# A change to a kernel

A Trainium2 kernel in raw Bass. Each change is traced through the code before it is run; then its result is given, and at the end why.

## The inputs

From the reference program:

~~~python
kernel_name = 'mk_conv_preact_d4_conv_nchw2048_r4_3a6150'
~~~

The reference program's inputs, by name, type and shape:

~~~text
x: float32 [4, 512, 16, 16]
L0_conv_w1: float32 [64, 512]
L0_conv_b1: float32 [64]
L0_conv_w2: float32 [64, 512]
L0_conv_b2: float32 [64]
L0_conv_w3: float32 [512, 512]
L0_conv_b3: float32 [512]
L0_conv_alpha: float32 [1]
L1_conv_conv_w: float32 [512, 512, 1, 9]
L1_conv_conv_b: float32 [512]
L1_conv_prelu_a: float32 []
L2_conv_w1: float32 [64, 512]
L2_conv_b1: float32 [64]
L2_conv_w2: float32 [64, 512]
L2_conv_b2: float32 [64]
L2_conv_w3: float32 [512, 512]
L2_conv_b3: float32 [512]
L2_conv_alpha: float32 [1]
L3_conv_W: float32 [512, 512, 9, 1]
L3_conv_b: float32 [512]
~~~

## The kernel

This version passes the check below. Parts that the changes do not touch are left out, as marked.

~~~python
from contextlib import ExitStack
import concourse.bass as bass
from concourse import mybir
from concourse.alu_op_type import AluOpType as ALU
F32 = mybir.dt.float32
BF16 = mybir.dt.bfloat16
ACT = mybir.ActivationFunctionType
AX_X = mybir.AxisListType.X
P = 128
N = 4
C = 512
K = C // P
T = 16
POS = T * T
PC = POS // P
D = C // 8
G = 32
CG = C // G
COLS = N * T
NC = N * K
EPS = 1e-5
B12_0, B3_0, AL_0, CB_1, PA_1, B12_2, B3_2, AL_2, CB_3, NPAR = 0, 1, 5, 6, 10, 11, 12, 16, 17, 21
SETS = 2
WARM_LOADS, WARM_MEANS, WARM_VARS, WARM_STATS = 12, 3, 16, 28
PARTS = 3
PAIR = 2
PHASES = [(0, (0,), 0), (0, (0,), 1), (0, (1,), 0), (0, (2,), 0), (0, (1,), 1),
          (1, (0,), 0), (1, (1,), 0), (1, (2,), 0), (0, (2,), 1), (1, (0, 1, 2), 1)]
class NormSems:
    def __init__(self, sem, l):
        self.stats = sem(f"stats_ready{l}")
        self.mean = sem(f"mean_summed{l}")
        self.vadd = sem(f"set_variances_ready{l}")
        self.var = sem(f"var_summed{l}")
        self.gvar = sem(f"gvar_ready{l}")
        self.rstd = sem(f"rstd_ready{l}")
        self.neg = sem(f"mean_negated{l}")
        self.done = sem(f"norm_ready{l}")
class AttentionSems:
    def __init__(self, sem, l):
        self.xn_ready = sem(f"xn_ready{l}")
        self.xnT_mm = sem(f"xnT_mm{l}")
        self.xnT_copied = sem(f"xnT_copied{l}")
        self.e_mm = sem(f"e_mm{l}")
        self.e_ready = sem(f"e_ready{l}")
        self.a_mm = sem(f"a_mm{l}")
        self.r_ready = sem(f"r_ready{l}")
        self.s_mm = sem(f"s_mm{l}")
        self.nmx_ready = sem(f"nmx_ready{l}")
        self.exp_done = sem(f"exp_done{l}")
        self.p_ready = sem(f"p_ready{l}")
        self.pt_mm = sem(f"pt_mm{l}")
        self.pt_copied = sem(f"pt_copied{l}")
        self.o_mm = sem(f"o_mm{l}")
        self.rx_done = sem(f"rx_done{l}")
        self.x_done = sem(f"x_done{l}")
        self.chain = sem(f"softmax_chain{l}")
class ScanSems:
    def __init__(self, sem, l):
        pairs = range(K // PAIR)
        self.w = sem(f"weight_parts_ready{l}")
        self.first = sem(f"first_state{l}")
        self.bias = sem(f"input_bias{l}")
        self.inb = [sem(f"inputs_ready{l}_{n}") for n in range(N)]
        self.y = [sem(f"products_done{l}_{u}") for u in pairs]
        self.terms = [sem(f"low_lin_ready{l}_{u}") for u in pairs]
        self.rest = [sem(f"state_rest_ready{l}_{u}") for u in pairs]
        self.state = [sem(f"state_ready{l}_{u}") for u in pairs]
        self.parts = [sem(f"state_parts_ready{l}_{u}") for u in pairs]
        self.taken = sem(f"state_taken{l}")
def preact_stack(nc, a):
    with ExitStack() as ctx:
        def sb(name, shape, dt=F32):
            return ctx.enter_context(nc.sbuf_tensor(name, shape, dt))
        def sem(name):
            return ctx.enter_context(nc.semaphore(name))
        bank = [ctx.enter_context(nc.psum_tensor(f"bank{b}", [P, 512], F32)) for b in range(8)]
        x0 = sb("x0", [P, N, K, POS])
        par = sb("par", [P, NPAR])
# ... lines 80 to 88 left out
        svar = sb("svar", [P, NC, SETS])
        dev = sb("dev", [P, NC, SETS])
        dev2 = sb("dev2", [P, NC, SETS])
        vadd = sb("vadd", [P, NC, SETS])
        gmean = sb("gmean", [P, NC])
        gvar = sb("gvar", [P, NC])
        mhalf = sb("mhalf", [P, NC])
        rstd = sb("rstd", [P, NC])
        gneg = sb("gneg", [P, NC])
        nmr = sb("nmr", [P, NC])
        zeros = sb("zeros", [P, 512], BF16)
        warm = sb("warm", [P, 1])
        xn = [sb(f"xn{s}", [P, K, POS]) for s in range(2)]
# ... lines 102 to 111 left out
        rx = sb("rx", [P, K, POS])
        state = sb("state", [P, 2, K, COLS])
        inb = sb("inb", [P, T, K, COLS])
        low = sb("low", [P, K, COLS])
        lin = sb("lin", [P, K, COLS])
        rest = sb("rest", [P, K, COLS])
        s_parts = sb("s_parts", [P, 2, PARTS, K, COLS], BF16)
        negb = sb("negb", [P, K])
        bmr = sb("bmr", [P, NC])
        oma = sb("oma", [P, 1])
# ... lines 122 to 127 left out
        s_mhalf = sem("mhalf_set")
        s_warm = sem("warmed_up")
        s_zeros = sem("zeros_set")
        s_out = sem("out_stored")
        norm = [NormSems(sem, l) for l in range(4)]
        att = {l: AttentionSems(sem, l) for l in (0, 2)}
        scan = {l: ScanSems(sem, l) for l in (1, 3)}
        s_dve = sem("vector_chain")
        def image_in(l, n):
            if l == 0:
                return x0[:, n]
            return xw.rearrange("p w k (n h) -> p n k h w", n=N)[:, n]
        def image_out(l, n):
            dst = xw if l == 0 else xh
            return dst.rearrange("p t k (n j) -> p n k t j", n=N)[:, n]
        def norm_rounds(l):
            return [(0, K), (K, NC)] if l == 0 else [(0, NC)]
        def std_rounds(l):
            return [(0, K), (K, NC)] if l in (0, 2) else [(0, NC)]
        def images(engine, image):
            image(0, 0, first=True)
            with engine.Fori(0, (N - 2) // 2) as pair:
                image(pair * 2 + 1, 1)
                image(pair * 2 + 2, 0)
            image(N - 1, 1, last=True)
        block = ctx.enter_context(nc.Block())
        @block.sync
        def _(sp):
            sp.dma_start(x0[:, 0], a["x"][:, 0]).then_inc(s_x[0], 16)
            sp.dma_start(gavg[:], a["gavg"]).then_inc(s_small, 16)
            sp.dma_start(par[:], a["par"]).then_inc(s_small, 16)
            sp.dma_start(ident[:], a["ident"]).then_inc(s_small, 16)
            sp.dma_start(w3[0][:], a["w3_0"]).then_inc(s_w3[0], 16)
            for n in range(1, N):
                sp.dma_start(x0[:, n], a["x"][:, n]).then_inc(s_x[n], 16)
            sp.dma_start(wc[1][:], a["wc1"]).then_inc(s_wc[1], 16)
            sp.dma_start(w12[2][:], a["w12_2"]).then_inc(s_w12[2], 16)
            sp.dma_start(w3[2][:], a["w3_2"]).then_inc(s_w3[2], 16)
            sp.dma_start(wc[3][:], a["wc3"]).then_inc(s_wc[3], 16)
            with sp.Fori(0, T) as i:
                t = i * -1 + (T - 1)
                sp.wait_ge(scan[3].taken, i + T)
                sp.dma_start(a["out"][:, t], xh[:, t]).then_inc(s_out, 16)
            sp.wait_ge(s_out, 16 * T)
        @block.tensor
        def _(pe):
            def keep_warm(count):
                for _ in range(count):
                    nc.tensor.matmul(bank[7][:], zeros[:, 0:P], zeros[:], start=True, stop=True)
            def group_means(l, r):
                s = norm[l]
                c0, c1 = norm_rounds(l)[r]
                pe.wait_ge(s.stats, c1)
                if l == 0:
                    pe.wait_ge(s_small, 48)
                nc.tensor.matmul(bank[4][:, 0:(c1 - c0) * SETS], gavg[:], st[:, c0:c1, :, 1],
                                 start=True, stop=True).then_inc(s.mean, 1)
            def group_variances(l, r):
                s = norm[l]
                c0, c1 = norm_rounds(l)[r]
                pe.wait_ge(s.vadd, r + 1)
                nc.tensor.matmul(bank[5][:, 0:(c1 - c0) * SETS], gavg[:], vadd[:, c0:c1],
                                 start=True, stop=True).then_inc(s.var, 1)
            def attention(l):
                s = att[l]
                pe.wait_ge(s_w12[l], 16)
                def relu_branch(xn_s, m, done):
                    for k in range(K):
                        mm = nc.tensor.matmul(bank[2 + m // 2][:, m % 2 * POS:(m % 2 + 1) * POS],
                                              w3[l][:, k, m * P:(m + 1) * P], xn_s[:, k],
                                              start=(k == 0), stop=(k == K - 1))
                    if done:
                        mm.then_inc(s.a_mm, 1)
                def image(n, h, first=False, last=False):
                    other_norms = l == 0 and first
                    for k in range(K):
                        pe.wait_ge(s.xn_ready, n * K + k + 1)
                        mm = nc.tensor.matmul(bank[1][:, 0:POS], w12[l][:, k], xn[h][:, k],
                                              start=(k == 0), stop=(k == K - 1))
                    mm.then_inc(s.e_mm, 1)
                    for pc in range(PC):
                        for k in range(K):
                            mm = nc.tensor.transpose(bank[6 + pc][:, k * P:(k + 1) * P],
                                                     xn[h][:, k, pc * P:(pc + 1) * P], ident[:])
                        mm.then_inc(s.xnT_mm, 1)
                    if first:
                        pe.wait_ge(s_w3[l], 16)
                    relu_branch(xn[h], 0, False)
                    pe.wait_ge(s.e_ready, (n + 1) * 2)
                    for ic in range(PC):
                        mm = nc.tensor.matmul(bank[0][:, ic * POS:(ic + 1) * POS],
                                              e1[:, ic * P:(ic + 1) * P], e2[:], start=True, stop=True)
                    mm.then_inc(s.s_mm, 1)
                    if other_norms:
                        group_means(0, 1)
                    relu_branch(xn[h], 1, True)
                    if other_norms:
                        group_variances(0, 1)
                    relu_branch(xn[h], 2, False)
                    pe.wait_ge(s.p_ready, (n + 1) * PC)
                    for jc in range(PC):
                        for ic in range(PC):
                            mm = nc.tensor.transpose(bank[1 - jc][:, ic * P:(ic + 1) * P],
                                                     prob[:, ic, jc * P:(jc + 1) * P], ident[:])
                        mm.then_inc(s.pt_mm, 1)
                    relu_branch(xn[h], 3, True)
                    pe.wait_ge(s.xnT_copied, (n + 1) * PC)
                    pe.wait_ge(s.pt_copied, (n + 1) * PC)
                    for m in range(K):
                        for jc in range(PC):
                            mm = nc.tensor.matmul(bank[4 + m // 2][:, m % 2 * POS:(m % 2 + 1) * POS],
                                                  xnT[:, jc, m * P:(m + 1) * P], probT[:, jc],
                                                  start=(jc == 0), stop=(jc == PC - 1))
                        if m % 2:
                            mm.then_inc(s.o_mm, 1)
                        if m == 1:
                            pe.wait_ge(s.r_ready, (n + 1) * K)
                images(pe, image)
            def scan_layer(l):
                s = scan[l]
                pe.wait_ge(s.w, PARTS)
                def step(q, h):
                    seen = set()
                    for j, (u, parts, v) in enumerate(PHASES):
                        first = all(o[2] != v for o in PHASES[:j])
                        final = all(o[2] != v for o in PHASES[j + 1:])
                        todo = [(k, m, wp, part) for m in range(PAIR) for k in range(u * PAIR, (u + 1) * PAIR)
                                for wp in range(PARTS) for part in parts]
                        for n, (k, m, wp, part) in enumerate(todo):
                            if (u, part) not in seen:
                                pe.wait_ge(s.parts[u], q * PARTS + part + 1)
                                seen.add((u, part))
                            c = v * PAIR + m
                            mm = nc.tensor.matmul(
                                bank[(K // PAIR) * h + v][:, m * COLS:(m + 1) * COLS],
                                w_parts[l][:, wp, k, c * P:(c + 1) * P], s_parts[:, h, part, k],
                                start=first and n == 0, stop=final and n == len(todo) - 1, skip_group_check=True)
                        if final:
                            mm.then_inc(s.y[v], 1)
                with pe.Fori(0, T - 1) as i:
                    for h in range(2):
                        step(i * 2 + h, h)
            def first_norm(l, warm):
                group_means(l, 0)
                keep_warm(WARM_MEANS)
                group_variances(l, 0)
                keep_warm(warm)
            pe.wait_ge(s_zeros, 1)
            keep_warm(WARM_LOADS)
            first_norm(0, WARM_VARS)
# ... lines 278 to 286 left out
        def _(act):
            act.dma_start(w12[0][:], a["w12_0"]).then_inc(s_w12[0], 16)
            def attention(l, b12, b3):
                s = att[l]
                def image(n, h, first=False, last=False):
                    act.wait_ge(s.e_mm, n + 1)
                    nc.scalar.activation(e1[:], bank[1][0:D, 0:POS], ACT.Relu,
                                         bias=par[0:D, b12:b12 + 1]).then_inc(s.e_ready, 1)
                    nc.scalar.activation(e2[:], bank[1][D:2 * D, 0:POS], ACT.Relu,
                                         bias=par[D:2 * D, b12:b12 + 1]).then_inc(s.e_ready, 1)
                    act.wait_ge(s.xnT_mm, n * PC + 1)
                    nc.scalar.copy(xnT[:, 0], bank[6][:]).then_inc(s.xnT_copied, 1)
                    act.wait_ge(s.nmx_ready, n + 1)
                    for ic in range(PC):
                        nc.scalar.activation(prob[:, ic], bank[0][:, ic * POS:(ic + 1) * POS], ACT.Exp,
                                             bias=nmx[:, ic:ic + 1], accum_out=rsum[:, ic:ic + 1])\
                            .then_inc(s.exp_done, 1)
                    def normalise_next():
                        act.wait_ge(norm[l].done, 2)
                        for k in range(K):
                            src, dst = image_in(l, n + 1)[:, k], xn[1 - h][:, k]
                            if l == 2:
                                dst = dst.rearrange("p (t j) -> p t j", t=T)
                            c = (n + 1) * K + k
                            nc.scalar.activation(dst, src, ACT.Identity, bias=nmr[:, bass.ds(c, 1)],
                                                 scale=rstd[:, bass.ds(c, 1)]).then_inc(s.xn_ready, 1)
                    late = l == 0 and first
                    for m in range(K):
                        if m == 0:
                            act.wait_ge(s.a_mm, n * 2 + 1)
                        if m == 2:
                            act.wait_ge(s.pt_mm, n * PC + 1)
                            nc.scalar.copy(probT[:, 0], bank[1][:, 0:POS]).then_inc(s.pt_copied, 1)
                            if not last and not late:
                                normalise_next()
                            act.wait_ge(s.a_mm, n * 2 + 2)
                        nc.scalar.activation(rel[:, m], bank[2 + m // 2][:, m % 2 * POS:(m % 2 + 1) * POS],
                                             ACT.Relu, bias=par[:, b3 + m:b3 + m + 1]).then_inc(s.r_ready, 1)
                    if late:
                        normalise_next()
                images(act, image)
            def scan_inputs(l, xr):
                act.wait_ge(scan[l].bias, 1)
                for n in (2, 3):
                    for k in range(K):
                        c = n * K + k
                        nc.scalar.activation(inb[:, 1:, k, n * T:(n + 1) * T], xr[:, 1:, k, n * T:(n + 1) * T],
                                             ACT.Identity, bias=bmr[:, c:c + 1], scale=rstd[:, c:c + 1])\
                            .then_inc(scan[l].inb[n], 1)
            act.wait_ge(s_mhalf, 1)
            nc.scalar.activation(warm[:], mhalf[:, 0:1], ACT.Exp).then_inc(s_warm, 1)
            act.wait_ge(s_small, 48)
            attention(0, B12_0, B3_0)
            scan_inputs(1, xw)
            attention(2, B12_2, B3_2)
            scan_inputs(3, xh)
        @block.vector
        def _(dve):
            chain = [0]
            def link(ins):
                chain[0] += 1
                ins.then_inc(s_dve, 1)
                dve.wait_ge(s_dve, chain[0])
            def image_stats(l, n, src):
                for k in range(K):
                    nc.vector.bn_stats(st[:, n * K + k].rearrange("p a b -> p (a b)"), src[:, k])\
                        .then_inc(norm[l].stats, 1)
            def set_variances(l, r):
                s = norm[l]
                c0, c1 = norm_rounds(l)[r]
                dve.wait_ge(s.stats, c1)
                nc.vector.tensor_scalar(svar[:, c0:c1], st[:, c0:c1, :, 2], SETS / POS, EPS, ALU.mult, ALU.add)\
                    .then_inc(s_dve, 1)
                chain[0] += 1
                dve.wait_ge(s.mean, r + 1)
                link(nc.vector.reduce_sum(gmean[:, c0:c1], bank[4][:, 0:(c1 - c0) * SETS]
                                          .rearrange("p (c s) -> p c s", s=SETS), AX_X))
                link(nc.vector.tensor_tensor(dev[:, c0:c1], st[:, c0:c1, :, 1],
                                             gmean[:, c0:c1].unsqueeze(2).to_broadcast([P, c1 - c0, SETS]),
                                             ALU.subtract))
                link(nc.vector.tensor_tensor(dev2[:, c0:c1], dev[:, c0:c1], dev[:, c0:c1], ALU.mult))
                nc.vector.tensor_tensor(vadd[:, c0:c1], svar[:, c0:c1], dev2[:, c0:c1], ALU.add)\
                    .then_inc(s.vadd, 1)
                nc.vector.tensor_scalar(gneg[:, c0:c1], gmean[:, c0:c1], -1.0, None, ALU.mult).then_inc(s.neg, 1)
            def variances(l, r):
                s = norm[l]
                c0, c1 = norm_rounds(l)[r]
                dve.wait_ge(s.var, r + 1)
                nc.vector.reduce_sum(gvar[:, c0:c1], bank[5][:, 0:(c1 - c0) * SETS]
                                     .rearrange("p (c s) -> p c s", s=SETS), AX_X).then_inc(s.gvar, 1)
            def normalise_first(l):
                dve.wait_ge(norm[l].done, 1)
                for k in range(K):
                    dst = xn[0][:, k]
                    if l == 2:
                        dst = dst.rearrange("p (t j) -> p t j", t=T)
                    nc.vector.tensor_scalar(dst, image_in(l, 0)[:, k], rstd[:, k:k + 1], nmr[:, k:k + 1],
                                            ALU.mult, ALU.add).then_inc(att[l].xn_ready, 1)
            def attention(l, alpha):
                s = att[l]
                def image(n, h, first=False, last=False):
                    other_norms = l == 0 and first
                    dve.wait_ge(s.xnT_mm, n * PC + 2)
                    nc.vector.tensor_copy(xnT[:, 1], bank[7][:]).then_inc(s.xnT_copied, 1)
                    dve.wait_ge(s.s_mm, n + 1)
                    nc.vector.reduce_max(mx[:], bank[0][:].rearrange("p (c j) -> p c j", c=PC), AX_X)\
                        .then_inc(s.chain, 1)
                    dve.wait_ge(s.chain, n * 2 + 1)
                    nc.vector.tensor_scalar(nmx[:], mx[:], -1.0, None, ALU.mult).then_inc(s.nmx_ready, 1)
                    if other_norms:
                        set_variances(0, 1)
                    dve.wait_ge(s.exp_done, (n + 1) * PC)
                    nc.vector.reciprocal(rrec[:], rsum[:]).then_inc(s.chain, 1)
                    dve.wait_ge(s.chain, n * 2 + 2)
                    for ic in range(PC):
                        nc.vector.tensor_scalar(prob[:, ic], prob[:, ic], rrec[:, ic:ic + 1],
                                                par[:, alpha:alpha + 1], ALU.mult, ALU.mult)\
                            .then_inc(s.p_ready, 1)
                    if other_norms:
                        variances(0, 1)
                    def add_residual(m):
                        dve.wait_ge(s.r_ready, n * K + m + 1)
                        dst, r, x = rx[:, m], rel[:, m], image_in(l, n)[:, m]
                        if l == 2:
                            dst, r = (v.rearrange("p (t j) -> p t j", t=T) for v in (dst, r))
                        nc.vector.tensor_tensor(dst, r, x, ALU.add).then_inc(s.rx_done, 1)
                    add_residual(0)
                    add_residual(1)
                    dve.wait_ge(s.pt_mm, n * PC + 2)
                    nc.vector.tensor_copy(probT[:, 1], bank[0][:, 0:POS]).then_inc(s.pt_copied, 1)
                    add_residual(2)
                    add_residual(3)
                    for b in range(2):
                        dve.wait_ge(s.o_mm, n * 2 + b + 1)
                        for m in (2 * b, 2 * b + 1):
                            dve.wait_ge(s.rx_done, n * K + m + 1)
                            o, r = (v.rearrange("p (t j) -> p t j", t=T)
                                    for v in (bank[4 + b][:, m % 2 * POS:(m % 2 + 1) * POS], rx[:, m]))
                            nc.vector.tensor_tensor(image_out(l, n)[:, m], o, r, ALU.add).then_inc(s.x_done, 1)
                        for m in (2 * b, 2 * b + 1):
                            dve.wait_ge(s.x_done, n * K + m + 1)
                            nc.vector.bn_stats(st[:, n * K + m].rearrange("p a b -> p (a b)"),
                                               image_out(l, n)[:, m]).then_inc(norm[l + 1].stats, 1)
                images(dve, image)
            def scan_layer(l, xr, cb):
                s = scan[l]
                dve.wait_ge(norm[l].done, 1)
                def wide(v):
                    return v[:].rearrange("p (n k) -> p k n", n=N).unsqueeze(3).to_broadcast([P, K, N, T])
                x_0 = xr[:, 0].rearrange("p k (n j) -> p k n j", j=T)
                s_0 = state[:, 0].rearrange("p k (n j) -> p k n j", j=T)
                link(nc.vector.tensor_tensor(s_0, x_0, wide(rstd), ALU.mult))
                nc.vector.tensor_tensor(s_0, s_0, wide(nmr), ALU.add).then_inc(s.first, 1)
                dve.wait_ge(s.first, 1)
                split = s_parts[:, 0]
                link(nc.vector.tensor_copy(split[:, 0], state[:, 0]))
                for u in range(K // PAIR):
                    dve.sem_inc(s.parts[u], 1)
                link(nc.vector.tensor_tensor(rest[:], state[:, 0], split[:, 0], ALU.subtract))
                link(nc.vector.tensor_copy(split[:, 1], rest[:]))
                for u in range(K // PAIR):
                    dve.sem_inc(s.parts[u], 1)
                link(nc.vector.tensor_tensor(split[:, 2], rest[:], split[:, 1], ALU.subtract))
                for u in range(K // PAIR):
                    dve.sem_inc(s.parts[u], 1)
                dve.wait_ge(s.bias, 1)
                for n in (0, 1):
                    for k in range(K):
                        c = n * K + k
                        nc.vector.tensor_scalar(inb[:, 1:, k, n * T:(n + 1) * T], xr[:, 1:, k, n * T:(n + 1) * T],
                                                rstd[:, c:c + 1], bmr[:, c:c + 1], ALU.mult, ALU.add)\
                            .then_inc(s.inb[n], 1)
                link(nc.vector.tensor_scalar(negb[:], par[:, cb:cb + K], -1.0, None, ALU.mult))
                def chunks(u):
                    return slice(u * PAIR, (u + 1) * PAIR)
                def product(u, h):
                    return bank[(K // PAIR) * h + u][:, 0:PAIR * COLS].rearrange("p (m c) -> p m c", m=PAIR)
                def relu_state(q, t, h, u):
                    dve.wait_ge(s.y[u], q + 1)
                    for k in range(u * PAIR, (u + 1) * PAIR):
                        last = nc.vector.scalar_tensor_tensor(
                            state[:, 1 - h, k], product(u, h)[:, k % PAIR], negb[:, k:k + 1], inb[:, t, k],
                            ALU.max, ALU.add)
                    last.then_inc(s.state[u], 1)
                    dve.wait_ge(s.state[u], q + 1)
                    nc.vector.tensor_copy(s_parts[:, 1 - h, 0, chunks(u)], state[:, 1 - h, chunks(u)])\
                        .then_inc(s.parts[u], 1)
                def prelu_low(q, t, h, u):
                    dve.wait_ge(s.y[u], q + 1)
                    nc.vector.tensor_tensor(low[:, chunks(u)], product(u, h),
                                            negb[:, chunks(u)].unsqueeze(2).to_broadcast([P, PAIR, COLS]),
                                            ALU.max).then_inc(s.terms[u], 1)
                def prelu_lin(q, t, h, u):
                    nc.vector.scalar_tensor_tensor(lin[:, chunks(u)], product(u, h), par[:, PA_1:PA_1 + 1],
                                                   inb[:, t, chunks(u)], ALU.mult, ALU.add)\
                        .then_inc(s.terms[u], 1)
                def prelu_first_part(q, t, h, u):
                    dve.wait_ge(s.terms[u], q * 2 + 2)
                    nc.vector.scalar_tensor_tensor(s_parts[:, 1 - h, 0, chunks(u)], low[:, chunks(u)], oma[:, 0:1],
                                                   lin[:, chunks(u)], ALU.mult, ALU.add).then_inc(s.parts[u], 1)
                def prelu_state(q, t, h, u):
                    nc.vector.scalar_tensor_tensor(state[:, 1 - h, chunks(u)], low[:, chunks(u)], oma[:, 0:1],
                                                   lin[:, chunks(u)], ALU.mult, ALU.add).then_inc(s.state[u], 1)
                def split_rest(q, t, h, u):
                    dve.wait_ge(s.parts[u], (q + 1) * PARTS + 1)
                    if l == 1:
                        dve.wait_ge(s.state[u], q + 1)
                    nc.vector.tensor_tensor(rest[:, chunks(u)], state[:, 1 - h, chunks(u)],
                                            s_parts[:, 1 - h, 0, chunks(u)], ALU.subtract).then_inc(s.rest[u], 1)
                def split_second(q, t, h, u):
                    dve.wait_ge(s.rest[u], q + 1)
                    nc.vector.tensor_copy(s_parts[:, 1 - h, 1, chunks(u)], rest[:, chunks(u)])\
                        .then_inc(s.parts[u], 1)
                def split_third(q, t, h, u):
                    dve.wait_ge(s.parts[u], (q + 1) * PARTS + 2)
                    nc.vector.tensor_tensor(s_parts[:, 1 - h, 2, chunks(u)], rest[:, chunks(u)],
                                            s_parts[:, 1 - h, 1, chunks(u)], ALU.subtract).then_inc(s.parts[u], 1)
                split = [(split_rest, 0), (split_second, 0), (split_third, 0),
                         (split_rest, 1), (split_second, 1), (split_third, 1)]
                stages = {
                    1: [(prelu_low, 0), (prelu_lin, 0), (prelu_first_part, 0), (prelu_state, 0),
                        (split_rest, 0), (prelu_low, 1), (split_second, 0), (prelu_lin, 1), (split_third, 0),
                        (prelu_first_part, 1), (prelu_state, 1)] + split[3:],
                    3: [(relu_state, 0)] + split[:3] + [(relu_state, 1)] + split[3:]}[l]
                def step(q, t, h):
                    if not (isinstance(q, int) and q == 0):
                        dve.wait_ge(s.taken, q)
                    for stage, u in stages:
                        stage(q, t, h, u)
                for n in range(N):
                    dve.wait_ge(s.inb[n], K)
                step(0, 1, 0)
                with dve.Fori(0, (T - 2) // 2) as i:
                    for h in range(2):
                        step(i * 2 + 1 + h, i * 2 + 2 + h, 1 - h)
                dve.wait_ge(s.taken, T - 1)
                step(T - 1, T - 2, 1)
                with dve.Fori(0, (T - 2) // 2) as i:
                    last = i * -2 + (T - 3)
                    for h in range(2):
                        step(i * 2 + T + h, last + -h, h)
            nc.vector.memset(zeros[:], 0.0).then_inc(s_zeros, 1)
            nc.vector.memset(mhalf[:], -0.5).then_inc(s_mhalf, 1)
            dve.wait_ge(s_x[0], 16)
            image_stats(0, 0, x0[:, 0])
# ... lines 532 to 539 left out
            dve.wait_ge(s_small, 48)
            nc.vector.tensor_scalar(oma[:], par[:, PA_1:PA_1 + 1], -1.0, 1.0, ALU.mult, ALU.add)\
                .then_inc(s_mhalf, 1)
            attention(0, AL_0)
            set_variances(1, 0)
            variances(1, 0)
            scan_layer(1, xw, CB_1)
            dve.wait_ge(scan[1].taken, 2 * T - 1)
            for n in range(N):
                image_stats(2, n, xw.rearrange("p w k (n h) -> p n k w h", n=N)[:, n])
            set_variances(2, 0)
            variances(2, 0)
            normalise_first(2)
            attention(2, AL_2)
            set_variances(3, 0)
            variances(3, 0)
            scan_layer(3, xh, CB_3)
        @block.gpsimd
        def _(pool):
            def inverse_std(l):
                s = norm[l]
                for i, (c0, c1) in enumerate(std_rounds(l)):
                    r = min(i + 1, len(norm_rounds(l)))
                    pool.wait_ge(s.gvar, r)
                    nc.gpsimd.tensor_tensor(rstd[:, c0:c1], gvar[:, c0:c1], mhalf[:, c0:c1], ALU.pow)\
                        .then_inc(s.rstd, 1)
                    pool.wait_ge(s.neg, r)
                    pool.wait_ge(s.rstd, i + 1)
                    nc.gpsimd.tensor_tensor(nmr[:, c0:c1], gneg[:, c0:c1], rstd[:, c0:c1], ALU.mult)\
                        .then_inc(s.done, 1)
            def split_weights(l):
                s = scan[l]
                pool.wait_ge(s_wc[l], 16)
                w = wc[l]
                nc.gpsimd.tensor_copy(w_parts[l][:, 0], w[:]).then_inc(s.w, 1)
                pool.wait_ge(s.w, 1)
                nc.gpsimd.tensor_tensor(w[:], w[:], w_parts[l][:, 0], ALU.subtract).then_inc(s_rest[l], 1)
                pool.wait_ge(s_rest[l], 1)
                nc.gpsimd.tensor_copy(w_parts[l][:, 1], w[:]).then_inc(s.w, 1)
                pool.wait_ge(s.w, 2)
                nc.gpsimd.tensor_tensor(w_parts[l][:, 2], w[:], w_parts[l][:, 1], ALU.subtract).then_inc(s.w, 1)
            def scan_layer(l, xr, cb):
                s = scan[l]
                pairs = range(K // PAIR)
                bias = par[:, cb:cb + K].unsqueeze(2).to_broadcast([P, K, COLS])
                pool.wait_ge(norm[l].done, 1)
                nc.gpsimd.tensor_tensor(bmr[:].rearrange("p (n k) -> p k n", n=N),
                                        nmr[:].rearrange("p (n k) -> p k n", n=N),
                                        par[:, cb:cb + K].unsqueeze(2).to_broadcast([P, K, N]), ALU.add).then_inc(s.bias, 1)
                pool.wait_ge(s.first, 1)
                nc.gpsimd.tensor_tensor(inb[:, 0], state[:, 0], bias, ALU.add).then_inc(s.taken, 1)
                with pool.Fori(0, (T - 2) // 2) as i:
                    for h in range(2):
                        t = i * 2 + 1 + h
                        for u in pairs:
                            pool.wait_ge(s.state[u], t)
                        nc.gpsimd.tensor_tensor(inb[:, t], state[:, 1 - h], bias, ALU.add).then_inc(s.taken, 1)
                def add_state(j, t, h):
                    for u in pairs:
                        pool.wait_ge(s.state[u], j)
                    nc.gpsimd.tensor_tensor(xr[:, t], xr[:, t], state[:, h], ALU.add).then_inc(s.taken, 1)
                add_state(T - 1, T - 1, 1)
                with pool.Fori(0, (T - 2) // 2) as i:
                    last = i * -2 + (T - 2)
                    for h in range(2):
                        add_state(i * 2 + T + h, last + -h, h)
                add_state(2 * T - 2, 0, 0)
            pool.wait_ge(s_mhalf, 1)
            inverse_std(0)
            split_weights(1)
            inverse_std(1)
            scan_layer(1, xw, CB_1)
            inverse_std(2)
            split_weights(3)
            inverse_std(3)
            scan_layer(3, xh, CB_3)
def kernel(**inputs):
    import numpy as np
    import concourse.bacc as bacc
    from concourse.bass_utils import run_bass_kernel_spmd
    def col(v):
        return np.asarray(v).reshape(K, P).T
    def weight(w):
        w = np.asarray(w)
        return np.ascontiguousarray(w.T.reshape(K, P, w.shape[0]).transpose(1, 0, 2))
    def whole(v):
        return np.repeat(np.asarray(v).reshape(1, 1), P, axis=0)
    i = {k: np.asarray(v) for k, v in inputs.items()}
    par = np.concatenate(
        [np.concatenate([i["L0_conv_b1"], i["L0_conv_b2"]])[:, None], col(i["L0_conv_b3"]), whole(i["L0_conv_alpha"]),
         col(i["L1_conv_conv_b"]), whole(i["L1_conv_prelu_a"]),
         np.concatenate([i["L2_conv_b1"], i["L2_conv_b2"]])[:, None], col(i["L2_conv_b3"]), whole(i["L2_conv_alpha"]),
         col(i["L3_conv_b"])], axis=1)
    group = np.arange(P) // CG
    arrays = {
        "x": np.ascontiguousarray(i["x"].reshape(N, K, P, T, T).transpose(2, 0, 1, 4, 3)).reshape(P, N, K, POS),
        "par": np.ascontiguousarray(par),
        "gavg": ((group[:, None] == group[None, :]) / (SETS * CG)).astype(np.float32),
        "ident": np.eye(P, dtype=np.float32),
        "w12_0": weight(np.concatenate([i["L0_conv_w1"], i["L0_conv_w2"]])),
        "w12_2": weight(np.concatenate([i["L2_conv_w1"], i["L2_conv_w2"]])),
        "w3_0": weight(i["L0_conv_w3"]),
        "w3_2": weight(i["L2_conv_w3"]),
        "wc1": weight(i["L1_conv_conv_w"][:, :, 0, i["L1_conv_conv_w"].shape[3] // 2]),
        "wc3": weight(i["L3_conv_W"][:, :, (i["L3_conv_W"].shape[2] - 1) // 2, 0]),
    }
    nc = bacc.Bacc("TRN2", target_bir_lowering=False, num_devices=1)
    aps = {k: nc.dram_tensor(f"in_{k}", v.shape, mybir.dt.from_np(v.dtype), kind="ExternalInput").ap()
           for k, v in arrays.items()}
    aps["out"] = nc.dram_tensor("result", (P, T, K, COLS), F32, kind="ExternalOutput").ap()
    preact_stack(nc, aps)
    r = run_bass_kernel_spmd(nc, [{f"in_{k}": v for k, v in arrays.items()}], core_ids=[0])
    out = r.results[0]["result"].reshape(P, T, K, N, T)
    return np.ascontiguousarray(out.transpose(3, 2, 0, 1, 4)).reshape(N, C, T, T)
~~~

## The check

Each version is built for the chip and then run in the instruction-level simulator with its race detector on. The run must end, and the outputs must be finite and agree with the reference within bounds. A version can fail by a data race, a semaphore race, a deadlock, NaN or inf, wrong values, a read of memory that it has not written, or a refusal by the build. The simulator fills memory that was never written with NaN and refuses most reads of bytes that still belong to an earlier tile.

## Change 1, to the kernel above

~~~diff
--- before.py
+++ after.py
@@ -24,8 +24,11 @@
 WARM_LOADS, WARM_MEANS, WARM_VARS, WARM_STATS = 12, 3, 16, 28
 PARTS = 3
 PAIR = 2
-PHASES = [(0, (0,), 0), (0, (0,), 1), (0, (1,), 0), (0, (2,), 0), (0, (1,), 1),
-          (1, (0,), 0), (1, (1,), 0), (1, (2,), 0), (0, (2,), 1), (1, (0, 1, 2), 1)]
+PHASES = {
+    1: [(0, (0,), 0), (0, (0,), 1), (0, (1,), 0), (0, (1,), 1), (0, (2,), 0),
+        (1, (0,), 0), (1, (1,), 0), (1, (2,), 0), (0, (2,), 1), (1, (0, 1, 2), 1)],
+    3: [(0, (0,), 0), (0, (0,), 1), (0, (1,), 0), (0, (2,), 0), (0, (1,), 1),
+        (1, (0,), 0), (1, (1,), 0), (1, (2,), 0), (0, (2,), 1), (1, (0, 1, 2), 1)]}
 class NormSems:
     def __init__(self, sem, l):
         self.stats = sem(f"stats_ready{l}")
@@ -35,6 +38,7 @@
         self.gvar = sem(f"gvar_ready{l}")
         self.rstd = sem(f"rstd_ready{l}")
         self.neg = sem(f"mean_negated{l}")
+        self.std = sem(f"root_ready{l}")
         self.done = sem(f"norm_ready{l}")
 class AttentionSems:
     def __init__(self, sem, l):
@@ -59,9 +63,10 @@
     def __init__(self, sem, l):
         pairs = range(K // PAIR)
         self.w = sem(f"weight_parts_ready{l}")
+        self.first_part = sem(f"first_state_rounded{l}")
         self.first = sem(f"first_state{l}")
         self.bias = sem(f"input_bias{l}")
-        self.inb = [sem(f"inputs_ready{l}_{n}") for n in range(N)]
+        self.inb = sem(f"inputs_ready{l}")
         self.y = [sem(f"products_done{l}_{u}") for u in pairs]
         self.terms = [sem(f"low_lin_ready{l}_{u}") for u in pairs]
         self.rest = [sem(f"state_rest_ready{l}_{u}") for u in pairs]
@@ -92,6 +97,10 @@
         vadd = sb("vadd", [P, NC, SETS])
         gmean = sb("gmean", [P, NC])
         gvar = sb("gvar", [P, NC])
+        root = sb("root", [P, NC])
+        inv = sb("inv", [P, NC])
+        half = sb("half", [P, NC])
+        err = sb("err", [P, NC])
         mhalf = sb("mhalf", [P, NC])
         rstd = sb("rstd", [P, NC])
         gneg = sb("gneg", [P, NC])
@@ -142,6 +151,8 @@
             return dst.rearrange("p t k (n j) -> p n k t j", n=N)[:, n]
         def norm_rounds(l):
             return [(0, K), (K, NC)] if l == 0 else [(0, NC)]
+        def o_bank(m):
+            return bank[(4, 4, 5, 6)[m]][:, (0, POS, 0, 0)[m]:(POS, 2 * POS, POS, POS)[m]]
         def std_rounds(l):
             return [(0, K), (K, NC)] if l in (0, 2) else [(0, NC)]
         def images(engine, image):
@@ -205,6 +216,8 @@
                         mm = nc.tensor.matmul(bank[1][:, 0:POS], w12[l][:, k], xn[h][:, k],
                                               start=(k == 0), stop=(k == K - 1))
                     mm.then_inc(s.e_mm, 1)
+                    if not first:
+                        pe.wait_ge(s.x_done, n * K)
                     for pc in range(PC):
                         for k in range(K):
                             mm = nc.tensor.transpose(bank[6 + pc][:, k * P:(k + 1) * P],
@@ -235,10 +248,10 @@
                     pe.wait_ge(s.pt_copied, (n + 1) * PC)
                     for m in range(K):
                         for jc in range(PC):
-                            mm = nc.tensor.matmul(bank[4 + m // 2][:, m % 2 * POS:(m % 2 + 1) * POS],
+                            mm = nc.tensor.matmul(o_bank(m),
                                                   xnT[:, jc, m * P:(m + 1) * P], probT[:, jc],
                                                   start=(jc == 0), stop=(jc == PC - 1))
-                        if m % 2:
+                        if m:
                             mm.then_inc(s.o_mm, 1)
                         if m == 1:
                             pe.wait_ge(s.r_ready, (n + 1) * K)
@@ -248,9 +261,9 @@
                 pe.wait_ge(s.w, PARTS)
                 def step(q, h):
                     seen = set()
-                    for j, (u, parts, v) in enumerate(PHASES):
-                        first = all(o[2] != v for o in PHASES[:j])
-                        final = all(o[2] != v for o in PHASES[j + 1:])
+                    for j, (u, parts, v) in enumerate(PHASES[l]):
+                        first = all(o[2] != v for o in PHASES[l][:j])
+                        final = all(o[2] != v for o in PHASES[l][j + 1:])
                         todo = [(k, m, wp, part) for m in range(PAIR) for k in range(u * PAIR, (u + 1) * PAIR)
                                 for wp in range(PARTS) for part in parts]
                         for n, (k, m, wp, part) in enumerate(todo):
@@ -327,18 +340,30 @@
                 images(act, image)
             def scan_inputs(l, xr):
                 act.wait_ge(scan[l].bias, 1)
-                for n in (2, 3):
+                for n in range(N):
                     for k in range(K):
                         c = n * K + k
-                        nc.scalar.activation(inb[:, 1:, k, n * T:(n + 1) * T], xr[:, 1:, k, n * T:(n + 1) * T],
+                        nc.scalar.activation(inb[:, 2:, k, n * T:(n + 1) * T], xr[:, 2:, k, n * T:(n + 1) * T],
                                              ACT.Identity, bias=bmr[:, c:c + 1], scale=rstd[:, c:c + 1])\
-                            .then_inc(scan[l].inb[n], 1)
-            act.wait_ge(s_mhalf, 1)
-            nc.scalar.activation(warm[:], mhalf[:, 0:1], ACT.Exp).then_inc(s_warm, 1)
+                            .then_inc(scan[l].inb, 1)
+            def load_table(i, function):
+                if i:
+                    act.wait_ge(s_warm, i)
+                nc.scalar.activation(warm[:], warm[:] if i else zeros[:, 0:1], function).then_inc(s_warm, 1)
+            def root_of_variance(l):
+                act.wait_ge(norm[l].gvar, 1)
+                nc.scalar.activation(root[:], gvar[:], ACT.Sqrt).then_inc(norm[l].std, 1)
+            act.wait_ge(s_zeros, 1)
+            load_table(0, ACT.Exp)
             act.wait_ge(s_small, 48)
             attention(0, B12_0, B3_0)
+            load_table(1, ACT.Sqrt)
+            root_of_variance(1)
             scan_inputs(1, xw)
+            load_table(2, ACT.Exp)
             attention(2, B12_2, B3_2)
+            load_table(3, ACT.Sqrt)
+            root_of_variance(3)
             scan_inputs(3, xh)
         @block.vector
         def _(dve):
@@ -374,6 +399,13 @@
                 dve.wait_ge(s.var, r + 1)
                 nc.vector.reduce_sum(gvar[:, c0:c1], bank[5][:, 0:(c1 - c0) * SETS]
                                      .rearrange("p (c s) -> p c s", s=SETS), AX_X).then_inc(s.gvar, 1)
+            def inverse_std(l):
+                s = norm[l]
+                dve.wait_ge(s.std, 1)
+                link(nc.vector.reciprocal(inv[:], root[:]))
+                link(nc.vector.scalar_tensor_tensor(half[:], inv[:], -0.5, gvar[:], ALU.mult, ALU.mult))
+                link(nc.vector.tensor_tensor(err[:], half[:], inv[:], ALU.mult))
+                nc.vector.scalar_tensor_tensor(rstd[:], err[:], 1.5, inv[:], ALU.add, ALU.mult).then_inc(s.rstd, 1)
             def normalise_first(l):
                 dve.wait_ge(norm[l].done, 1)
                 for k in range(K):
@@ -416,32 +448,38 @@
                     nc.vector.tensor_copy(probT[:, 1], bank[0][:, 0:POS]).then_inc(s.pt_copied, 1)
                     add_residual(2)
                     add_residual(3)
-                    for b in range(2):
-                        dve.wait_ge(s.o_mm, n * 2 + b + 1)
-                        for m in (2 * b, 2 * b + 1):
+                    for i, ms in enumerate(((0, 1), (2,), (3,))):
+                        dve.wait_ge(s.o_mm, n * 3 + i + 1)
+                        for m in ms:
                             dve.wait_ge(s.rx_done, n * K + m + 1)
                             o, r = (v.rearrange("p (t j) -> p t j", t=T)
-                                    for v in (bank[4 + b][:, m % 2 * POS:(m % 2 + 1) * POS], rx[:, m]))
+                                    for v in (o_bank(m), rx[:, m]))
                             nc.vector.tensor_tensor(image_out(l, n)[:, m], o, r, ALU.add).then_inc(s.x_done, 1)
-                        for m in (2 * b, 2 * b + 1):
+                        for m in ms:
                             dve.wait_ge(s.x_done, n * K + m + 1)
                             nc.vector.bn_stats(st[:, n * K + m].rearrange("p a b -> p (a b)"),
                                                image_out(l, n)[:, m]).then_inc(norm[l + 1].stats, 1)
                 images(dve, image)
             def scan_layer(l, xr, cb):
                 s = scan[l]
-                dve.wait_ge(norm[l].done, 1)
+                nc.vector.tensor_scalar(negb[:], par[:, cb:cb + K], -1.0, None, ALU.mult).then_inc(s_dve, 1)
+                chain[0] += 1
                 def wide(v):
                     return v[:].rearrange("p (n k) -> p k n", n=N).unsqueeze(3).to_broadcast([P, K, N, T])
-                x_0 = xr[:, 0].rearrange("p k (n j) -> p k n j", j=T)
-                s_0 = state[:, 0].rearrange("p k (n j) -> p k n j", j=T)
-                link(nc.vector.tensor_tensor(s_0, x_0, wide(rstd), ALU.mult))
-                nc.vector.tensor_tensor(s_0, s_0, wide(nmr), ALU.add).then_inc(s.first, 1)
-                dve.wait_ge(s.first, 1)
+                def strip(v):
+                    return v.rearrange("p k (n j) -> p k n j", j=T)
+                dve.wait_ge(norm[l].rstd, 1)
+                link(nc.vector.tensor_tensor(strip(rest[:]), strip(xr[:, 0]), wide(rstd), ALU.mult))
+                nc.vector.tensor_tensor(nmr[:], gneg[:], rstd[:], ALU.mult).then_inc(norm[l].done, 1)
+                dve.wait_ge(norm[l].done, 1)
                 split = s_parts[:, 0]
-                link(nc.vector.tensor_copy(split[:, 0], state[:, 0]))
+                nc.vector.tensor_tensor(strip(split[:, 0]), strip(rest[:]), wide(nmr), ALU.add)\
+                    .then_inc(s.first_part, 1)
                 for u in range(K // PAIR):
                     dve.sem_inc(s.parts[u], 1)
+                nc.vector.tensor_tensor(strip(state[:, 0]), strip(rest[:]), wide(nmr), ALU.add).then_inc(s.first, 1)
+                dve.wait_ge(s.first_part, 1)
+                dve.wait_ge(s.first, 1)
                 link(nc.vector.tensor_tensor(rest[:], state[:, 0], split[:, 0], ALU.subtract))
                 link(nc.vector.tensor_copy(split[:, 1], rest[:]))
                 for u in range(K // PAIR):
@@ -449,14 +487,9 @@
                 link(nc.vector.tensor_tensor(split[:, 2], rest[:], split[:, 1], ALU.subtract))
                 for u in range(K // PAIR):
                     dve.sem_inc(s.parts[u], 1)
+                link(nc.vector.tensor_tensor(strip(rest[:]), strip(xr[:, 1]), wide(rstd), ALU.mult))
                 dve.wait_ge(s.bias, 1)
-                for n in (0, 1):
-                    for k in range(K):
-                        c = n * K + k
-                        nc.vector.tensor_scalar(inb[:, 1:, k, n * T:(n + 1) * T], xr[:, 1:, k, n * T:(n + 1) * T],
-                                                rstd[:, c:c + 1], bmr[:, c:c + 1], ALU.mult, ALU.add)\
-                            .then_inc(s.inb[n], 1)
-                link(nc.vector.tensor_scalar(negb[:], par[:, cb:cb + K], -1.0, None, ALU.mult))
+                link(nc.vector.tensor_tensor(strip(inb[:, 1]), strip(rest[:]), wide(bmr), ALU.add))
                 def chunks(u):
                     return slice(u * PAIR, (u + 1) * PAIR)
                 def product(u, h):
@@ -468,9 +501,6 @@
                             state[:, 1 - h, k], product(u, h)[:, k % PAIR], negb[:, k:k + 1], inb[:, t, k],
                             ALU.max, ALU.add)
                     last.then_inc(s.state[u], 1)
-                    dve.wait_ge(s.state[u], q + 1)
-                    nc.vector.tensor_copy(s_parts[:, 1 - h, 0, chunks(u)], state[:, 1 - h, chunks(u)])\
-                        .then_inc(s.parts[u], 1)
                 def prelu_low(q, t, h, u):
                     dve.wait_ge(s.y[u], q + 1)
                     nc.vector.tensor_tensor(low[:, chunks(u)], product(u, h),
@@ -480,17 +510,16 @@
                     nc.vector.scalar_tensor_tensor(lin[:, chunks(u)], product(u, h), par[:, PA_1:PA_1 + 1],
                                                    inb[:, t, chunks(u)], ALU.mult, ALU.add)\
                         .then_inc(s.terms[u], 1)
-                def prelu_first_part(q, t, h, u):
+                def prelu_state(q, t, h, u):
                     dve.wait_ge(s.terms[u], q * 2 + 2)
-                    nc.vector.scalar_tensor_tensor(s_parts[:, 1 - h, 0, chunks(u)], low[:, chunks(u)], oma[:, 0:1],
-                                                   lin[:, chunks(u)], ALU.mult, ALU.add).then_inc(s.parts[u], 1)
-                def prelu_state(q, t, h, u):
                     nc.vector.scalar_tensor_tensor(state[:, 1 - h, chunks(u)], low[:, chunks(u)], oma[:, 0:1],
                                                    lin[:, chunks(u)], ALU.mult, ALU.add).then_inc(s.state[u], 1)
+                def split_first(q, t, h, u):
+                    dve.wait_ge(s.state[u], q + 1)
+                    nc.vector.tensor_copy(s_parts[:, 1 - h, 0, chunks(u)], state[:, 1 - h, chunks(u)])\
+                        .then_inc(s.parts[u], 1)
                 def split_rest(q, t, h, u):
                     dve.wait_ge(s.parts[u], (q + 1) * PARTS + 1)
-                    if l == 1:
-                        dve.wait_ge(s.state[u], q + 1)
                     nc.vector.tensor_tensor(rest[:, chunks(u)], state[:, 1 - h, chunks(u)],
                                             s_parts[:, 1 - h, 0, chunks(u)], ALU.subtract).then_inc(s.rest[u], 1)
                 def split_second(q, t, h, u):
@@ -501,21 +530,19 @@
                     dve.wait_ge(s.parts[u], (q + 1) * PARTS + 2)
                     nc.vector.tensor_tensor(s_parts[:, 1 - h, 2, chunks(u)], rest[:, chunks(u)],
                                             s_parts[:, 1 - h, 1, chunks(u)], ALU.subtract).then_inc(s.parts[u], 1)
-                split = [(split_rest, 0), (split_second, 0), (split_third, 0),
-                         (split_rest, 1), (split_second, 1), (split_third, 1)]
                 stages = {
-                    1: [(prelu_low, 0), (prelu_lin, 0), (prelu_first_part, 0), (prelu_state, 0),
-                        (split_rest, 0), (prelu_low, 1), (split_second, 0), (prelu_lin, 1), (split_third, 0),
-                        (prelu_first_part, 1), (prelu_state, 1)] + split[3:],
-                    3: [(relu_state, 0)] + split[:3] + [(relu_state, 1)] + split[3:]}[l]
+                    1: [(prelu_low, 0), (prelu_lin, 0), (prelu_state, 0), (split_first, 0), (split_rest, 0),
+                        (prelu_low, 1), (split_second, 0), (prelu_lin, 1), (split_third, 0),
+                        (prelu_state, 1), (split_first, 1), (split_rest, 1), (split_second, 1), (split_third, 1)],
+                    3: [(stage, u) for u in range(K // PAIR)
+                        for stage in (relu_state, split_first, split_rest, split_second, split_third)]}[l]
                 def step(q, t, h):
                     if not (isinstance(q, int) and q == 0):
                         dve.wait_ge(s.taken, q)
                     for stage, u in stages:
                         stage(q, t, h, u)
-                for n in range(N):
-                    dve.wait_ge(s.inb[n], K)
                 step(0, 1, 0)
+                dve.wait_ge(s.inb, NC)
                 with dve.Fori(0, (T - 2) // 2) as i:
                     for h in range(2):
                         step(i * 2 + 1 + h, i * 2 + 2 + h, 1 - h)
@@ -543,6 +570,7 @@
             attention(0, AL_0)
             set_variances(1, 0)
             variances(1, 0)
+            inverse_std(1)
             scan_layer(1, xw, CB_1)
             dve.wait_ge(scan[1].taken, 2 * T - 1)
             for n in range(N):
@@ -553,6 +581,7 @@
             attention(2, AL_2)
             set_variances(3, 0)
             variances(3, 0)
+            inverse_std(3)
             scan_layer(3, xh, CB_3)
         @block.gpsimd
         def _(pool):
@@ -607,11 +636,9 @@
             pool.wait_ge(s_mhalf, 1)
             inverse_std(0)
             split_weights(1)
-            inverse_std(1)
             scan_layer(1, xw, CB_1)
             inverse_std(2)
             split_weights(3)
-            inverse_std(3)
             scan_layer(3, xh, CB_3)
 def kernel(**inputs):
     import numpy as np
~~~

### Trace

1. The hunks, in order.
 - `PHASES` becomes a dict per layer. Layer 1 swaps two entries, and PE indexes it by `l`.
 - New semaphores are `std` and `first_part`. `inb` becomes one semaphore.
 - New buffers are `root`, `inv`, `half` and `err`, each [P,16] fp32.
 - `o_bank(m)` puts m=0,1 in bank 4, m=2 in bank 5 and m=3 in bank 6. PE gains `pe.wait_ge(s.x_done, n * K)`, and `o_mm` counts 3 per image.
 - ACT fills `inb[:, 2:]` for all n, loads tables through `warm`, and takes `Sqrt` of `gvar`.
 - DVE gains `inverse_std`. Its head of `scan_layer` is rewritten around `rest`, `nmr`, `split[:, 0]`, `state[:, 0]` and `inb[:, 1]`, with `negb` earlier.
 - The stages change (`split_first`), the `inb` wait moves after `step(0, 1, 0)`, and Pool drops `inverse_std(1)` and `inverse_std(3)`.

2. PHASES[1]. Output v=0 appears at entries 0,2,4,5,6,7 and v=1 at 1,3,8,9. Start falls on entries 0 and 1, stop on 7 and 9. Every (u, part) pair still reaches both v once. Only the first matmul in each bank has start. The m=1 columns find clear bits and overwrite, as the Trainium skill's PSUM page describes. The sums are complete.

3. Space grows by four buffers of 64 bytes per partition, which is small.

4. Bank 6 now carries both the transposes and output m=3. Could the m=3 matmul overwrite a transpose not yet copied? `pe.wait_ge(s.xnT_copied, (n + 1) * PC)` comes before the output matmuls. Could the next transposes overwrite m=3 before DVE reads it? Image 1 waits for `x_done` 4, image 2 for 8, image 3 for 12, and DVE increments four times per image after its PSUM reads. After image 3, `group_means(1, 0)` waits for 16 stats, each issued after its add. Both directions are ordered.

5. `o_mm`: PE increments after m=1, 2 and 3. For n=0 DVE waits for 1, 2, 3; for n=1, 4, 5, 6; for n=3, 10, 11, 12. DVE reads bank 4 while PE writes bank 5, then reads 5 while PE writes 6. Does the new `x_done` wait make a cycle? Image n-1's adds need its outputs, `rel` and `rx`, all of which come from work issued before that wait. No cycle.

6. ACT tables. `load_table(0, ...)` reads `zeros`, filled before `s_zeros` reaches 1. The later calls wait for `s_warm` 1, 2, 3 and read 1, 1, e, all positive and finite. Whether a left-out line waits on `s_warm` is not visible.

7. `inverse_std(1)`: ACT waits for `gvar` 1 and increments `std`; DVE waits for it. Then inv = 1/root, half = -0.5·inv·v, err = -0.5·v·inv², rstd = (err + 1.5)·inv. This is one Newton step for v^-0.5, and v already holds EPS. `link` closes each dependent pair. Earlier ACT readers of `rstd` and `nmr` precede the `Sqrt` in ACT's queue, and `std` carries that order to DVE.

8. Does anything cover `gneg`, incremented only on `neg`, before DVE reads it for `nmr`? DVE is a strict FIFO by the Trainium skill's PSUM page, and it has since waited on completions of later DVE instructions, such as the links of `inverse_std`. `nmr` then increments `done` once, and Pool's `bmr` waits for it. With Pool's own two calls gone, `done` still gets its one increment in layers 1 and 3.

9. Head of `scan_layer`, lines in issue order:
 `nc.vector.tensor_tensor(strip(split[:, 0]), strip(rest[:]), wide(nmr), ALU.add)` with `.then_inc(s.first_part, 1)`;
 `dve.sem_inc(s.parts[u], 1)` for u = 0, 1;
 the `state[:, 0]` add with `.then_inc(s.first, 1)`;
 only then `dve.wait_ge(s.first_part, 1)`.
 The old head issued `link(nc.vector.tensor_copy(split[:, 0], state[:, 0]))`, and `link` contains a wait on completion, so the increments came after the write had landed.

10. Who waits on `parts`? PE at q=0, entry 0, does `pe.wait_ge(s.parts[u], q * PARTS + part + 1)`, which is `parts[0]` >= 1, and then reads `s_parts[:, 0, 0, k]` as its moving operand. Does another wait hold PE back until `first_part`? The only earlier one in `scan_layer` is `pe.wait_ge(s.w, PARTS)`, satisfied by Pool's weight split, which has no tie to this write. `norm[1].done` and `s.first` are not waited for by PE.

11. Does queue order on DVE save it? The write is an engine instruction and `sem_inc` carries no engine work. The Trainium skill, on PSUM (Engine vs sequencer instructions), says a sequencer instruction waits only for earlier ones to be dispatched, so an increment on it is not a completion signal. The last DVE wait before the write is `norm[l].done`, which covers `nmr` and the DVE instructions before it, not this write. So `parts[0]` and `parts[1]` can become 1 while the 256 columns per partition are still being written, and PE can read them.

12. Are parts 1 and 2 alike? Each pair of increments there follows a `link`, so both are ordered. The `s_parts[:, 0, 0]` bytes alone are exposed, in layers 1 and 3.

13. Inputs. DVE writes `inb[:, 1]` under a link after `bias`; `step(0, 1, 0)` reads t=1 only. ACT makes 16 increments and DVE waits for NC=16 before t=2 is read. Pool's first rewrite of `inb[:, 1]` waits for `state` 1 on both pairs. Pool changes `xr` only from `state` 15, after the `inb` wait. Ordered.

14. Stages. For q=0 `prelu_state` waits for `terms` 2, `split_first` for `state` 1, `split_rest` for `parts` 4 and `split_third` for 5. Layer 3 reaches the same counts with `relu_state`. At q=30 `split_rest` waits for 94, which the earlier 93 plus `split_first` provide. No hang.

15. Weighing. Counts, banks and arithmetic hold. The one finding is the early `parts` increment: the DVE write of `s_parts[:, 0, 0]` and the PE read of it have no completion between them. It is first met at the start of layer 1's scan. A detector should report this pair whether or not the values come out right, so a data race is the forecast.

Verdict before the run: it fails with a data race (chance of passing: 8 in 100).

### Result

The version failed with a data race.

~~~text
RaceCondition: Single-core race (core 0)
READ(s_parts) without proper synchronization with prior op WRITE(s_parts) which is DVE instruction #128, but this READ is only synchronized with DVE instructions through #127.
Prior Instruction I-1788 : DVE TensorTensor wait:S[norm_ready1]>=1 out=[dt.bfloat16@s_parts_set:[[1536, 128], [1, 256]]] in=[dt.float32@rest_set:[[256, 128], [1, 256]], dt.float32@nmr_set:[[16, 128], [1, 4], [4, 4], [0, 16]]] op=AluOpType.add  update:S[first_state_rounded1]++1
Current Instruction I-382 :  PE Matmult wait:S[state_parts_ready1_0]>=R[PE_tmp_379] out=[dt.float32@bank0_set:[[512, 128], [1, 64]]] in=[dt.bfloat16@s_parts_set:[[1536, 128], [1, 64]], dt.bfloat16@w_parts_1_set:[[6144, 128], [1, 128]]] start_tensor_calc=True stop_tensor_calc=False tile_size=(128, 128) tile_position=(0, 0) 
~~~

## Trying a fix

Step 11 found it: I-1788, DVE #128, writes `split[:, 0]` and signals `first_state_rounded1`, while PE's I-382 is released by `state_parts_ready1_0` from a bare `sem_inc`, known only through #127. The increments must follow `dve.wait_ge(s.first_part, 1)`; the state add can stay ahead.

~~~diff
--- before.py
+++ after.py
@@ -476,8 +476,8 @@
                 nc.vector.tensor_tensor(strip(split[:, 0]), strip(rest[:]), wide(nmr), ALU.add)\
                     .then_inc(s.first_part, 1)
+                nc.vector.tensor_tensor(strip(state[:, 0]), strip(rest[:]), wide(nmr), ALU.add).then_inc(s.first, 1)
+                dve.wait_ge(s.first_part, 1)
                 for u in range(K // PAIR):
                     dve.sem_inc(s.parts[u], 1)
-                nc.vector.tensor_tensor(strip(state[:, 0]), strip(rest[:]), wide(nmr), ALU.add).then_inc(s.first, 1)
-                dve.wait_ge(s.first_part, 1)
                 dve.wait_ge(s.first, 1)
                 link(nc.vector.tensor_tensor(rest[:], state[:, 0], split[:, 0], ALU.subtract))
~~~

Both increments now follow the completion of the `split[:, 0]` write, so PE's reads are ordered in layers 1 and 3. Every `parts` count is unchanged, and no space or semaphore is added. The new wait depends only on a DVE instruction already issued, so no cycle arises. The remaining risk is a later fault that the first race hid, in the rewritten normalisation or scan; the recounted waits show none. Chance of passing: 88 in 100.

The patched version passed the check.

The patched version passed the check; it was not run on a chip. The pass confirms the cause. The patch cures the fault, and the increments wait for the `split[:, 0]` write alone, so the `state[:, 0]` add may still overlap PE's first reads. "The increments must follow `dve.wait_ge(s.first_part, 1)`" is too strong: writes split per pair could each raise `parts`. "The new wait" is not new; only the increments moved.

## Why change 1 failed

The deciding rule is the one that step 11 cites: an increment on a sequencer instruction can fire once earlier engine instructions are dispatched, so with no wait or explicit drain after the write it does not signal the write's completion. Before the change, the wait inside `link` stood between the write of `split[:, 0]` and the `sem_inc` lines, and protected PE's read. A chip would be exposed too: PE could read stale or half-written state parts.

The trace in hindsight. Steps 9 to 11 decided it, and they hold: the increment detached from the write, PE's sole dependence on `parts`, and a last DVE wait that does not cover the write. One step is false. Step 14 says "At q=30 `split_rest` waits for 94, which the earlier 93 plus `split_first` provide"; the last step is q = 6·2 + 16 + 1 = 29, where the wait is for 91 and the earlier count is 3 + 29·3 = 90. The finding of no hang is unaffected. Step 4 rests on a left-out call of `group_means(1, 0)`. Step 6 says that whether a left-out line waits on `s_warm` is not visible. The pass of the patched version supports steps 2, 4, 5, 7 and 13 in the simulator, since the patch leaves that code unchanged.

To carry over. Where a standalone `sem_inc` is to announce a write and no other wait orders the consumer, check that it stands after an explicit drain of that engine, or after a wait for the completion of that write or of a later instruction in the same in-order engine queue. Otherwise attach the increment to such an engine instruction itself.
